# A change to a kernel

A Trainium2 kernel in raw Bass. Each change is traced through the code before it is run; then its result is given, and at the end why.

## The inputs

The reference program's inputs, by name, type and shape:

~~~text
x: float32 [8, 512, 512]
ctx_768: float32 [8, 77, 384]
L0_xattn_Wq: float32 [512, 512]
L0_xattn_Wk: float32 [384, 512]
L0_xattn_Wv: float32 [384, 512]
L0_xattn_Wo: float32 [512, 512]
L0_xattn_bo: float32 [512]
L0_ffn_clip_x: float32 [1]
L0_ffn_clip_down: float32 [1]
L0_ffn_w_gate: float32 [1408, 512]
L0_ffn_w_up: float32 [1408, 512]
L0_ffn_w_down: float32 [512, 1408]
~~~

## The kernel

This version passes the check below.

~~~python
import concourse.bass as bass
from concourse import mybir
from contextlib import ExitStack
class Chain:
    def __init__(self, nc, ctx):
        self.nc, self.ctx = nc, ctx
        self.sems, self.count = {}, {}
        self.queue = {k: [] for k in ("pe", "act", "dve", "pool", "sp")}
        self.seen = {k: {} for k in self.queue}
    def add(self, engine, fn, waits=(), sig=None, by=1):
        need = []
        for tok in waits:
            if tok is None:
                continue
            name, value = tok
            if self.seen[engine].get(name, 0) < value:
                self.seen[engine][name] = value
                need.append((self.sems[name], value))
        sem = None
        if sig is not None:
            if sig not in self.sems:
                self.sems[sig] = self.ctx.enter_context(self.nc.semaphore(sig))
                self.count[sig] = 0
            sem = self.sems[sig]
            self.count[sig] += by
        self.queue[engine].append((need, fn, sem, by))
        return (sig, self.count[sig]) if sig is not None else None
    def dma(self, engine, out, in_, waits, sig):
        f32, f32r = mybir.dt.float32, mybir.dt.float32r
        out, in_ = (v.bitcast(f32) if v.dtype == f32r else v for v in (out, in_))
        return self.add(engine, lambda e: e.dma_start(out, in_), waits, sig, 16)
    def run(self, engine, e):
        for need, fn, sem, by in self.queue[engine]:
            for s, v in need:
                e.wait_ge(s, v)
            ins = fn(e)
            if sem is not None:
                ins.then_inc(sem, by)
class Tokens(dict):
    def get(self, key):
        return None if isinstance(key, int) and key < 0 else self[key]
def block_kernel(nc, x, xT, ctxT, Wq, Wk, Wv, Wo, bo, clip_x, clip_h, w_gate, w_up, w_down, out):
    f32, f32r, bf16 = mybir.dt.float32, mybir.dt.float32r, mybir.dt.bfloat16
    ALU, ACT, AX = mybir.AluOpType, mybir.ActivationFunctionType, mybir.AxisListType
    NB, L, H, D, I = 8, 77, 8, 512, 1408
    NT, NI = 32, 11
    HL = H * L
    MAGIC = 12582912.0
    EPS = 1e-5
    DEPTH = 6
    ctx = ExitStack()
    with ctx:
        c = Chain(nc, ctx)
        add, dma = c.add, c.dma
        def sb(stack, name, shape, dt=f32):
            return stack.enter_context(nc.sbuf_tensor(name, shape, dt))
        def dram(name, shape, dt):
            return nc.dram_tensor(name, shape, dt, kind="Internal").ap()
        kd = dram("k_blocks", (NB, 128, 1232), f32)
        vd = dram("v_halves", (NB * L, 2, D), f32)
        x1d = dram("x1_rows", (NT, 128, D), f32)
        n2d = dram("n2_rows", (NT, 128, D), f32)
        wgud = dram("wgu_ints", (128, 4, 2 * I), bf16)
        wdd = dram("wd_ints", (128, NI, D), bf16)
        hd = dram("h_spill", (2, 128, NI * 512), f32)
        identF = sb(ctx, "identF", [128, 128])
        identB = sb(ctx, "identB", [128, 128], bf16)
        ones = sb(ctx, "ones", [128, 128])
        bob = sb(ctx, "bob", [128, D])
        sdb = sb(ctx, "sdb", [128, D])
        r8 = sb(ctx, "r8", [128, NT])
        va = sb(ctx, "va", [128, NT])
        vb = sb(ctx, "vb", [128, NT])
        r2 = sb(ctx, "r2", [128, NT])
        mr2 = sb(ctx, "mr2", [128, NT])
        mhalf = sb(ctx, "mhalf", [128, 1])
        magic = sb(ctx, "magic", [128, 1])
        amx = sb(ctx, "amx", [128, NT])
        hmx = sb(ctx, "hmx", [128, NB * NI])
        mv1 = sb(ctx, "mv1", [128, NT, 2])
        mv2 = sb(ctx, "mv2", [128, NT, 2])
        bn1 = sb(ctx, "bn1", [128, 2, 6])
        bn2 = sb(ctx, "bn2", [128, 2, 6])
        wmx = sb(ctx, "wmx", [128, 26])
        wsc = sb(ctx, "wsc", [128, 26])
        wiv = sb(ctx, "wiv", [128, 26])
        fsc = sb(ctx, "fsc", [128, 22])
        mx8 = sb(ctx, "mx8", [128, 2, H])
        sm8 = sb(ctx, "sm8", [128, 2, H])
        rs8 = sb(ctx, "rs8", [128, 2, H])
        clips = sb(ctx, "clips", [1, 2])
        sge = sb(ctx, "sge", [1, 2])
        sgp = sb(ctx, "sgp", [1, 2])
        sg = sb(ctx, "sg", [1, 2])
        warm = sb(ctx, "warm", [1, 2])
        gcol = sb(ctx, "gcol", [128, 2])
        gtop = sb(ctx, "gtop", [1, 2])
        gsc = sb(ctx, "gsc", [1, 2, 2])
        g2 = sb(ctx, "g2", [128, 2, 2])
        early = ExitStack()
        wqs = sb(early, "wqs", [128, 2, 4, D], f32r)
        xTr = sb(early, "xTr", [128, 4, 512])
        xTs = sb(early, "xTs", [128, 2, 4, 512], f32r)
        XR = 9
        xn = sb(early, "xn", [128, XR, D])
        wos = sb(early, "wos", [128, 2, 4, D], f32r)
        setup = ExitStack()
        wkr = sb(setup, "wkr", [128, 3, D])
        ctr = sb(setup, "ctr", [128, 3, NB * L])
        wks = sb(setup, "wks", [128, 2, 3, D], f32r)
        wqr = sb(setup, "wqr", [128, 4, D])
        wvr = sb(setup, "wvr", [128, 3, D])
        wor = sb(setup, "wor", [128, 4, D])
        cts = sb(setup, "cts", [128, 2, 3, NB * L], f32r)
        wvs = sb(setup, "wvs", [128, 2, 3, D], f32r)
        vst = sb(setup, "vst", [128, 2, 2, D], f32r)
        kst = sb(setup, "kst", [128, NB, 2, 4, 2 * L], f32r)
        setup.close()
        late = ExitStack()
        UR = 3
        P = sb(late, "P", [128, UR, 640])
        kbd = sb(late, "kbd", [128, 2, 2, 4, 2 * L], f32r)
        qs = sb(late, "qs", [128, 2, 2, 4, 512], f32r)
        RR = 3
        os_ = sb(late, "os", [128, 2, 4, 512], f32r)
        x1 = sb(late, "x1", [128, RR, D])
        n2 = sb(late, "n2", [128, RR, D])
        vbd = sb(late, "vbd", [128, 2, 8, 128], f32r)
        pts = sb(late, "pts", [128, 2, 5, 512], f32r)
        wraw = sb(late, "wraw", [128, 2, I])
        wint = sb(late, "wint", [128, I], bf16)
        wstg = sb(late, "wstg", [128, NI, 128], bf16)
        late.close()
        early.close()
        tail = ExitStack()
        wgu = sb(tail, "wgu", [128, 4 * 2 * I], bf16)
        n2b = sb(tail, "n2b", [128, 2, 4, D])
        qb = sb(tail, "qb", [128, 4, D], bf16)
        nT = sb(tail, "nT", [128, 2, 4, 512], bf16)
        SR = 3
        sil = sb(tail, "sil", [128, SR, 512])
        wd = sb(tail, "wd", [128, NI, D], bf16)
        h = sb(tail, "h", [128, DEPTH, NI, 512])
        tail.close()
        QO = ctx.enter_context(nc.psum_tensor("QO", [128, 1024], f32))
        SP = ctx.enter_context(nc.psum_tensor("SP", [128, 1024], f32))
        PTP = ctx.enter_context(nc.psum_tensor("PTP", [128, 1024], f32))
        WOP = ctx.enter_context(nc.psum_tensor("WOP", [128, 512], f32))
        MI = ctx.enter_context(nc.psum_tensor("MI", [128, 512], f32))
        state = {"use": 0, "lo": []}
        def three(ps, pairs):
            def fn(e):
                n = len(pairs)
                for i, (lh, ll, rh, rl) in enumerate(pairs):
                    e.matmul(ps, lh, rh, start=(i == 0), stop=False)
                    e.matmul(ps, lh, rl, start=False, stop=False)
                    m = e.matmul(ps, ll, rh, start=False, stop=(i == n - 1))
                return m
            return fn
        def qo_product(pairs_of, width, rows, waits, outs, out_waits):
            n = state["use"]
            state["use"] += 1
            bank = QO[0:rows, (n % 2) * 512:(n % 2) * 512 + width]
            free = state["lo"][n - 2] if n >= 2 else None
            t = add("pe", three(bank, pairs_of), [free, *waits], "qo_mm")
            for k, (view, hi, lo) in enumerate(outs(bank)):
                th = add("act", lambda e, a=hi, b=view: e.activation(a, b, ACT.Copy), [t, *out_waits],
                         "qo_hi")
                tl = add("dve", lambda e, a=lo, b=view, h_=hi: e.tensor_tensor(
                    a, b, h_.bitcast(f32), ALU.subtract), [th, *out_waits], "qo_lo")
                last = (th, tl)
            state["lo"].append(last[1])
            return last
        def copy(engine, dst, src, waits, sig):
            if engine == "act":
                return add("act", lambda e: e.activation(dst, src, ACT.Copy), waits, sig)
            return add(engine, lambda e: e.tensor_copy(dst, src), waits, sig)
        def less(engine, dst, a, b, waits, sig):
            return add(engine, lambda e: e.tensor_tensor(dst, a, b.bitcast(f32), ALU.subtract), waits, sig)
        t_wq = dma("sp", wqr[:, :, :], Wq.rearrange("(k p) n -> p k n", p=128), [], "ld_wq")
        t_ctx = dma("sp", ctr[:, :, :], ctxT.rearrange("(k p) n -> p k n", p=128), [], "ld_ctx")
        t_wk = dma("sp", wkr[:, :, :], Wk.rearrange("(k p) n -> p k n", p=128), [], "ld_wk")
        xT_v = xT.rearrange("(k p) n -> p k n", p=128)
        def load_xT(b, waits):
            return dma("sp", xTr[:, :, :], xT_v[:, :, b * 512:(b + 1) * 512], waits, "ld_xT")
        t_xT = {0: load_xT(0, [])}
        t_wv = dma("sp", wvr[:, :, :], Wv.rearrange("(k p) n -> p k n", p=128), [], "ld_wv")
        x_v = x.rearrange("(t p) d -> t p d", p=128)
        t_xn = Tokens()
        def load_xn(n, waits):
            t_xn[n] = dma("sp", xn[:, n % XR, :], x_v[n], waits, f"ld_xn{n % XR}")
        load_xn(0, [])
        t_wo = dma("sp", wor[:, :, :], Wo.rearrange("(k p) n -> p k n", p=128), [], "ld_wo")
        for n in range(1, 4):
            load_xn(n, [])
        t_bo = dma("sp", bob[:, :], bo.partition_broadcast(128), [], "ld_bo")
        dma("act", clips[0:1, 0:1], clip_x.rearrange("(a n) -> a n", a=1), [], "ld_clip")
        t_clip = dma("act", clips[0:1, 1:2], clip_h.rearrange("(a n) -> a n", a=1), [], "ld_clip")
        t_ones = add("pool", lambda e: e.memset(ones[:, :], 1.0), [], "c_one")
        t_kz = add("pool", lambda e: e.memset(kst[:, :, :, :, :].bitcast(f32), 0.0), [], "c_kz")
        t_mh = add("pool", lambda e: e.memset(mhalf[:, :], -0.5), [], "c_mh")
        t_mg = add("pool", lambda e: e.memset(magic[:, :], MAGIC), [], "c_mg")
        t_id = []
        for m in (identF, identB):
            t = add("pool", lambda e, m=m: e.memset(m[:, :], 0.0), [], "c_id")
            t_id.append(add("pool", lambda e, m=m: e.affine_select(
                out=m[:, :], in_=m[:, :], compare_op=ALU.not_equal, fill=1.0, base=0,
                pattern=[[-1, 128]], channel_multiplier=1), [t], "c_id"))
        t_idF, t_idB = t_id
        def colsum(e):
            for k in range(4):
                m = e.matmul(WOP[:, :], ones[:, :], wqr[:, k, :], start=(k == 0), stop=(k == 3))
            return m
        t_cs = add("pe", colsum, [t_ones, t_wq], "wq_sum")
        for k in range(3):
            t = copy("act", cts[:, 0, k, :], ctr[:, k, :], [t_ctx], "sp_hi")
            t_ctxl = less("dve", cts[:, 1, k, :], ctr[:, k, :], cts[:, 0, k, :], [t], "sp_lo")
        for k in range(3):
            t = copy("act", wks[:, 0, k, :], wkr[:, k, :], [t_wk], "sp_hi")
            t_wkl = less("dve", wks[:, 1, k, :], wkr[:, k, :], wks[:, 0, k, :], [t], "sp_lo")
        t_k = {}
        def k_part(half, j):
            s = slice(half * 308, half * 308 + 308)
            w = slice(j * 128, j * 128 + 128)
            b4 = slice(4 * half, 4 * half + 4)
            pairs = [(wks[:, 0, k, w], wks[:, 1, k, w], cts[:, 0, k, s], cts[:, 1, k, s])
                     for k in range(3)]
            last = qo_product(pairs, 308, 128, [t_ctxl, t_wkl], lambda bank: [
                (bank[64 * g:64 * g + 64, :].rearrange("p (b l) -> p b l", b=4),
                 kst[64 * g:64 * g + 64, b4, 0, j, L * g:L * g + L],
                 kst[64 * g:64 * g + 64, b4, 1, j, L * g:L * g + L]) for g in range(2)], [t_kz])
            if j == 3:
                for b0, b1 in ((0, 1), (1, 4)) if half == 0 else ((4, 8),):
                    t = dma("sp", kd[b0:b1].rearrange("b p n -> p b n"),
                            kst[:, b0:b1].rearrange("p b a j n -> p b (a j n)"), list(last), f"st_k{b0}")
                    for b in range(b0, b1):
                        t_k[b] = t
            return last[1]
        t_wql, t_xTs = [], {0: []}
        for m in range(8):
            if m < 4:
                t = add("dve", lambda e, k=m: e.scalar_tensor_tensor(
                    out=wqr[:, k, :], in0=WOP[:, :], scalar=-1.0 / D, in1=wqr[:, k, :],
                    op0=ALU.mult, op1=ALU.add), [t_cs], "wq_c")
            t_kl = k_part(m // 4, m % 4)
            if m < 4:
                t = copy("act", wqs[:, 0, m, :], wqr[:, m, :], [t], "sp_hi")
                t_wql = [less("pool", wqs[:, 1, m, :], wqr[:, m, :], wqs[:, 0, m, :], [t], "wq_lo")]
            elif m < 6:
                for k, eng in ((2 * (m - 4), "dve"), (2 * (m - 4) + 1, "pool")):
                    t = copy("act", xTs[:, 0, k, :], xTr[:, k, :], [t_xT[0]], "xT_hi")
                    t = less(eng, xTs[:, 1, k, :], xTr[:, k, :], xTs[:, 0, k, :], [t], "xT_lo_" + eng)
                    t_xTs[0] = t_xTs[0][-1:] + [t]
        t_c = ("wq_c", 4)
        t_v = Tokens()
        def v_rows(r):
            m = min(128, NB * L - r * 128)
            w = slice(r * 128, r * 128 + m)
            pairs = [(cts[:, 0, k, w], cts[:, 1, k, w], wvs[:, 0, k, :], wvs[:, 1, k, :])
                     for k in range(3)]
            last = qo_product(pairs, 512, m, [t_wvl, t_ctxl], lambda bank: [
                (bank, vst[0:m, r % 2, 0, :], vst[0:m, r % 2, 1, :])], [t_v.get(r - 2)])
            t_v[r] = dma("sp", vd[r * 128:r * 128 + m], vst[0:m, r % 2], list(last), f"st_v{r % 2}")
        t_qh, t_S, t_sub, t_PT, t_PV, t_pl, t_Wo = [Tokens() for _ in range(7)]
        t_kb, t_vb, t_exp, t_norm, t_r8, t_xb, t_x1, t_x1s, t_n2, t_n2s, t_am, t_mv2, t_r2 = [
            Tokens() for _ in range(13)]
        t_bn1, t_qlo, t_oss, t_st2, t_wmx, t_wsc = [Tokens() for _ in range(6)]
        def q_chunk(b, m):
            w = slice(m * 128, m * 128 + 128)
            pairs = [(wqs[:, 0, k, w], wqs[:, 1, k, w], xTs[:, 0, k, :], xTs[:, 1, k, :])
                     for k in range(4)]
            reuse = t_S.get(4 * (b - 2) + 3)
            last = qo_product(pairs, 512, 128, [*t_wql, *t_xTs[b]], lambda bank: [
                (bank, qs[:, b % 2, 0, m, :], qs[:, b % 2, 1, m, :])],
                [reuse, t_wkl, t_ctxl, *t_wql, t_wvl, t_wol])
            t_qlo[b] = last[1]
            t_qh[b, m] = ("qo_mm", c.count["qo_mm"])
        def load_kb(b):
            t_kb[b] = dma("sp", kbd[:, b % 2].rearrange("p a j n -> p (a j n)"), kd[b],
                          [t_k[b], t_S.get(4 * (b - 2) + 3), t_kl], f"ld_kb{b % 2}")
        BLOCKS = [(0, 0), (1, 0), (1, 1), (2, 1), (2, 2), (3, 2), (3, 3), (4, 3)]
        def load_vb(b):
            at = 0
            while at < HL:
                hh, l0, ch, p0 = at // L, at % L, at // 128, at % 128
                n = min(L - l0, 128 - p0)
                blk = BLOCKS.index((ch, hh // 2))
                t = dma("sp", vbd[p0:p0 + n, :, blk, (hh % 2) * 64:(hh % 2) * 64 + 64],
                        vd[b * L + l0:b * L + l0 + n, :, hh * 64:hh * 64 + 64],
                        [t_v[(b * L + L - 1) // 128], t_v[b * L // 128], t_PV.get(b - 1), t_vz], "ld_vb")
                at += n
            t_vb[b] = t
        def S(n):
            b, t = n // 4, n % 4
            w = slice(t * 128, t * 128 + 128)
            def fn(e):
                for j in range(4):
                    o = SP[:, (j // 2) * 512 + (j % 2) * 154:(j // 2) * 512 + (j % 2) * 154 + 154]
                    e.matmul(o, qs[:, b % 2, 0, j, w], kbd[:, b % 2, 0, j, :], start=(j % 2 == 0),
                             stop=False, skip_group_check=True)
                    e.matmul(o, qs[:, b % 2, 0, j, w], kbd[:, b % 2, 1, j, :], start=False,
                             stop=False, skip_group_check=True)
                    m = e.matmul(o, qs[:, b % 2, 1, j, w], kbd[:, b % 2, 0, j, :], start=False,
                                 stop=True, skip_group_check=True)
                return m
            t_S[n] = add("pe", fn, [t_qlo[b], t_kb[b], t_sub.get(n - 1)], "S_mm")
        S4 = SP[:, :].rearrange("p (a c) -> p a c", a=2)[:, :, 0:308].rearrange(
            "p a (h l) -> p a h l", h=4)
        t_mx, t_ag1, t_sum, t_rec = [Tokens() for _ in range(4)]
        def soft_max(n):
            mx = mx8[:, n % 2, :].rearrange("p (a h) -> p a h", a=2)
            t_mx[n] = add("dve", lambda e: e.reduce_max(mx, S4, AX.X), [t_S[n], t_sub.get(n - 2)],
                          "sm_max")
        def soft_sub(n):
            u = P[:, n % UR, 0:HL].rearrange("p (a h l) -> p a h l", a=2, h=4)
            mb = mx8[:, n % 2, :].rearrange("p (a h) -> p a h", a=2).unsqueeze(3).broadcast_to(
                [128, 2, 4, L])
            t_sub[n] = add("dve", lambda e: e.tensor_tensor(u, S4, mb, ALU.subtract),
                           [t_mx[n], t_PT.get(n - UR), t_kl], "sm_sub")
        def soft_exp(n):
            t_exp[n] = add("act", lambda e: e.activation(P[:, n % UR, 0:HL], P[:, n % UR, 0:HL], ACT.Exp,
                                                         scale=r8[:, n:n + 1]),
                           [t_sub[n], t_r8[n]], "sm_exp")
        def soft_sum(n):
            u = P[:, n % UR, 0:HL].rearrange("p (h l) -> p h l", h=H)
            t_sum[n] = add("dve", lambda e: e.reduce_sum(sm8[:, n % 2, :], u, AX.X), [t_exp[n]], "sm_sum")
        def soft_rec(n):
            t_rec[n] = add("dve", lambda e: e.reciprocal(rs8[:, n % 2, :], sm8[:, n % 2, :]),
                           [t_sum[n], t_norm.get(n - 2)], "sm_rec")
        def soft_norm(n):
            u = P[:, n % UR, 0:HL].rearrange("p (h l) -> p h l", h=H)
            rb = rs8[:, n % 2, :].unsqueeze(2).broadcast_to([128, H, L])
            t_norm[n] = add("pool", lambda e: e.tensor_tensor(u, u, rb, ALU.mult), [t_rec[n]], "sm_nrm")
        def PT(n):
            b, t = n // 4, n % 4
            def fn(e):
                for k in range(5):
                    m = e.transpose(PTP[:, k * 128:k * 128 + 128], P[:, n % UR, k * 128:k * 128 + 128],
                                    identF[:, :])
                return m
            t_PT[n] = add("pe", fn, [t_norm[n], t_pl.get(n - 1), t_pz, t_idF], "PT")
        def PT_halves(n):
            b, t = n // 4, n % 4
            src = PTP[:, 0:640].rearrange("p (k c) -> p k c", k=5)
            w = slice(t * 128, t * 128 + 128)
            th = copy("act", pts[:, 0, :, w], src, [t_PT[n], t_PV.get(b - 1), t_v[2], t_k[0], t_k[1], t_k[4]], "PT_hi")
            t_pl[n] = less("dve", pts[:, 1, :, w], src, pts[:, 0, :, w], [th], "PT_lo")
        def PV(b, j):
            pairs = [(vbd[:, 0, i, :], vbd[:, 1, i, :], pts[:, 0, ch, :], pts[:, 1, ch, :])
                     for i, (ch, jj) in enumerate(BLOCKS) if jj == j]
            last = qo_product(pairs, 512, 128, [t_pl[4 * b + 3], t_vb[b]], lambda bank: [
                (bank, os_[:, 0, j, :], os_[:, 1, j, :])], [t_Wo.get(4 * b - 1)] + t_flat)
            t_oss[b, j] = last[1]
            t_PV[b] = ("qo_mm", c.count["qo_mm"])
        def wo_bank(n):
            return {28: SP[:, 0:512], 29: SP[:, 512:1024], 31: PTP[:, 0:512]}.get(n, WOP[:, :])
        def wo(n):
            b, t = n // 4, n % 4
            w = slice(t * 128, t * 128 + 128)
            free = t_x1.get(n - 1) if n < 28 else (t_sub[31], None, t_x1[27], t_pl[31])[n - 28]
            for j in range(4):
                def fn(e, j=j):
                    e.matmul(wo_bank(n), os_[:, 0, j, w], wos[:, 0, j, :], start=(j == 0), stop=False)
                    e.matmul(wo_bank(n), os_[:, 0, j, w], wos[:, 1, j, :], start=False, stop=False)
                    return e.matmul(wo_bank(n), os_[:, 1, j, w], wos[:, 0, j, :], start=False,
                                    stop=(j == 3))
                t_Wo[n] = add("pe", fn, [t_oss[b, j], t_wol, free, t_c], "Wo_mm")
        def first_stats(n):
            t_bn1[n] = add("dve", lambda e: e.bn_stats(out=bn1[:, n % 2, :], in_=xn[:, n % XR, :]),
                           [t_xn[n]], "st1")
        def first_aggr(n):
            t_ag1[n] = add("dve", lambda e: e.bn_aggr(out=mv1[:, n, :], in_=bn1[:, n % 2, :]),
                           [t_bn1[n]], "ag1")
        def first_scale(n):
            t1 = add("pool", lambda e: e.tensor_scalar(va[:, n:n + 1], mv1[:, n, 1:2], EPS, 64.0,
                                                       ALU.add, ALU.mult), [t_ag1[n]], "va")
            t_r8[n] = add("pool", lambda e: e.tensor_tensor(r8[:, n:n + 1], va[:, n:n + 1], mhalf[:, :],
                                                            ALU.pow), [t1, t_mh], "r8")
        def first_bias(n):
            t_xb[n] = add("pool", lambda e: e.tensor_tensor(xn[:, n % XR, :], xn[:, n % XR, :],
                                                            bob[:, :], ALU.add), [t_bn1[n], t_bo], "xb")
        def residual(n):
            k = n % RR
            t_x1[n] = add("dve", lambda e: e.tensor_tensor(x1[:, k, :], wo_bank(n), xn[:, n % XR, :],
                                                           ALU.add),
                          [t_Wo[n], t_xb[n], t_x1s.get(n - RR), t_n2.get(n - RR)] + t_flat, "x1")
            t_x1s[n] = dma("sp", x1d[n], x1[:, k, :], [t_x1[n]], f"st_x1_{k}")
        def second_stats(n):
            t_st2[n] = add("dve", lambda e: e.bn_stats(out=bn2[:, n % 2, :], in_=x1[:, n % RR, :]),
                           [t_x1[n]], "st2")
        def second_aggr(n):
            t_mv2[n] = add("dve", lambda e: e.bn_aggr(out=mv2[:, n, :], in_=bn2[:, n % 2, :]), [t_st2[n]],
                           "ag2")
        def second_scale(n):
            t1 = add("pool", lambda e: e.tensor_scalar(vb[:, n:n + 1], mv2[:, n, 1:2], EPS, 1.0,
                                                       ALU.add, ALU.mult), [t_mv2[n]], "vb")
            t2 = add("pool", lambda e: e.tensor_tensor(r2[:, n:n + 1], vb[:, n:n + 1], mhalf[:, :],
                                                       ALU.pow), [t1, t_mh], "r2")
            t_r2[n] = add("pool", lambda e: e.tensor_scalar(mr2[:, n:n + 1], mv2[:, n, 0:1],
                                                            r2[:, n:n + 1], -1.0, ALU.mult, ALU.mult),
                          [t2], "mr2")
        def normed(n):
            k = n % RR
            t_n2[n] = add("act", lambda e: e.activation(n2[:, k, :], x1[:, k, :], ACT.Identity,
                                                        bias=mr2[:, n:n + 1], scale=r2[:, n:n + 1]),
                          [t_r2[n], t_n2s.get(n - RR), t_am.get(n - RR)], "n2")
            t_n2s[n] = dma("sp", n2d[n], n2[:, k, :], [t_n2[n]], f"st_n2_{k}")
        def largest(n):
            t_am[n] = add("dve", lambda e: e.tensor_reduce(amx[:, n:n + 1], n2[:, n % RR, :], AX.X,
                                                           ALU.max, apply_absolute_value=True),
                          [t_n2[n]], "amx")
        t_xhs = {}
        def split_hi(b, k):
            t_xhs[b, k] = copy("act", xTs[:, 0, k, :], xTr[:, k, :], [t_xT[b], t_qh[b - 1, 3]], "xT_hi")
        def split_lo(b, k):
            t_xTs[b] = [less("pool", xTs[:, 1, k, :], xTr[:, k, :], xTs[:, 0, k, :], [t_xhs[b, k]],
                             "xT_lo_pool")]
        wg_v = w_gate.rearrange("(r p) n -> r p n", p=128)
        wu_v = w_up.rearrange("(r p) n -> r p n", p=128)
        wd_v = w_down.rearrange("(r p) n -> r p n", p=128)
        t_wr, t_wy, t_wb, t_wt, t_we, t_ws, t_wiv = [Tokens() for _ in range(7)]
        t_we["last"] = t_ws["last"] = None
        def w_row(i):
            return (wg_v[i], 4) if i < 11 else (wu_v[i - 11], 4) if i < 22 else (wd_v[i - 22], NI)
        def w_load(i):
            src, n = w_row(i)
            t_wr[i] = dma("sp", wraw[:, i % 2, 0:n * 128], src, [t_wb.get(i - 2), t_k[0], t_k[1], t_k[4]],
                          f"ld_w{i % 2}")
        def w_top(i):
            v = wraw[:, i % 2, 0:w_row(i)[1] * 128]
            t_wmx[i] = add("dve", lambda e: e.tensor_reduce(wmx[:, i:i + 1], v, AX.X, ALU.max,
                                                            apply_absolute_value=True), [t_wr[i]], "w_mx")
        def w_scale(i):
            t_wsc[i] = add("dve", lambda e: e.tensor_scalar_mul(wsc[:, i:i + 1], wmx[:, i:i + 1],
                                                                1.0 / 127.0), [t_wmx[i]], "w_sc")
        def w_inverse(i):
            t_wiv[i] = add("dve", lambda e: e.reciprocal(wiv[:, i:i + 1], wsc[:, i:i + 1]), [t_wsc[i]],
                           "w_iv")
        def w_round(i):
            n = w_row(i)[1]
            v = wraw[:, i % 2, 0:n * 128]
            t_wy[i] = add("act", lambda e: e.activation(v, v, ACT.Identity, bias=magic[:, :],
                                                        scale=wiv[:, i:i + 1]), [t_wiv[i], t_mg], "w_y")
            t_wb[i] = add("pool", lambda e: e.tensor_scalar(wint[:, 0:n * 128], v, -MAGIC, 1.0, ALU.add,
                                                            ALU.mult), [t_wy[i], t_wt.get(i - 1)], "w_int")
        MIb = MI[:, :].bitcast(bf16)
        def w_turn(i, part):
            n = w_row(i)[1]
            k0, k1 = 8 * part, min(n, 8 * part + 8)
            def fn(e):
                for k in range(k0, k1):
                    m = e.transpose(MIb[:, (k - k0) * 128:(k - k0) * 128 + 128],
                                    wint[:, k * 128:k * 128 + 128], identB[:, :])
                return m
            t_wt[i] = add("pe", fn, [t_wb[i], t_idB, t_we.get("last")], "w_tr")
            t_we["last"] = add("act", lambda e: e.activation(
                wstg[:, k0:k1, :], MIb[:, 0:(k1 - k0) * 128].rearrange("p (k c) -> p k c", c=128),
                ACT.Copy), [t_wt[i], t_ws.get("last")], "w_ev")
            if k1 == n:
                dst = (wgud[:, :, i * 128:i * 128 + 128] if i < 22
                       else wdd[:, :, (i - 22) * 128:(i - 21) * 128])
                t_ws["last"] = dma("sp", dst, wstg[:, 0:n, :], [t_we["last"]], "st_w")
        for k in range(3):
            t = copy("act", wvs[:, 0, k, :], wvr[:, k, :], [t_wv], "wv_hi")
            t_wvl = less("dve", wvs[:, 1, k, :], wvr[:, k, :], wvs[:, 0, k, :], [t], "wv_lo")
        first_stats(0)
        first_aggr(0)
        first_scale(0)
        t_woh = copy("act", wos[:, 0], wor[:, :, :], [t_wo], "wo_hi")
        t_wol = None
        for m in range(4):
            q_chunk(0, m)
            if m in (1, 2):
                first_stats(m)
                first_aggr(m)
                first_scale(m)
        t_wol = less("pool", wos[:, 1], wor[:, :, :], wos[:, 0], [t_woh], "wo_lo")
        for n in range(3):
            first_bias(n)
        t_pz = add("pool", lambda e: e.memset(P[:, :, HL:640], 0.0), [t_kl], "c_pz")
        load_kb(0)
        t_xT[1] = load_xT(1, t_xTs[0])
        S(0)
        soft_max(0)
        soft_sub(0)
        soft_exp(0)
        soft_sum(0)
        soft_rec(0)
        v_rows(0)
        soft_norm(0)
        load_kb(1)
        v_rows(1)
        for k in range(4):
            split_hi(1, k)
            split_lo(1, k)
        v_rows(2)
        t_sge = add("act", lambda e: e.activation(sge[:, :], clips[:, :], ACT.Exp, scale=-1.0),
                    [t_clip], "sg_e")
        t_sg = add("dve", lambda e: e.tensor_scalar_add(sgp[:, :], sge[:, :], 1.0), [t_sge], "sg_p")
        t_sg = add("dve", lambda e: e.reciprocal(sg[:, :], sgp[:, :]), [t_sg], "sg")
        def attend(s):
            b, t = s // 4, s % 4
            on = {"s": s + 1 < NT, "x": s + 3 < NT, "wo": s >= 5, "n2": s >= 6, "w": 1 <= s < 27,
                  "turn": 2 <= s < 28, "pv": t == 0 and b >= 1}
            two = s >= 24 and on["turn"]
            def when(key, fn, *args):
                if on[key]:
                    fn(*args)
            def x_in():
                if s + 4 < NT:
                    load_xn(s + 4, [t_x1.get(s + 4 - XR)])
            if s < 26:
                w_load(s)
            if t == 0 and b + 2 < NB:
                t_xT[b + 2] = load_xT(b + 2, t_xTs[b + 1])
            if t == 0:
                when("n2", normed, s - 6)
                when("x", first_stats, s + 3)
                when("w", w_top, s - 1)
                when("x", first_aggr, s + 3)
                when("w", w_scale, s - 1)
                when("x", first_scale, s + 3)
                when("wo", wo, s - 5)
                when("wo", residual, s - 5)
                x_in()
                when("w", w_inverse, s - 1)
                when("wo", second_stats, s - 5)
                when("pv", PV, b - 1, 0)
                when("wo", second_aggr, s - 5)
                when("wo", second_scale, s - 5)
                if two:
                    w_turn(s - 2, 0)
                when("pv", PV, b - 1, 1)
                when("s", S, s + 1)
                when("s", soft_max, s + 1)
                when("s", soft_sub, s + 1)
                when("s", soft_exp, s + 1)
                when("pv", PV, b - 1, 2)
                PT(s)
                when("n2", largest, s - 6)
                when("s", soft_sum, s + 1)
                when("s", soft_rec, s + 1)
                when("pv", PV, b - 1, 3)
                if 1 <= b < NB:
                    load_vb(b)
                if 1 <= b and b + 1 < NB:
                    load_kb(b + 1)
                PT_halves(s)
            else:
                when("n2", normed, s - 6)
                when("s", S, s + 1)
                when("s", soft_max, s + 1)
                when("s", soft_sub, s + 1)
                when("s", soft_exp, s + 1)
                when("n2", largest, s - 6)
                when("w", w_top, s - 1)
                when("s", soft_sum, s + 1)
                when("w", w_scale, s - 1)
                when("s", soft_rec, s + 1)
                when("w", w_inverse, s - 1)
                if two:
                    w_turn(s - 2, 0)
                if b + 1 < NB and t < 3:
                    q_chunk(b + 1, t)
                    if t == 2:
                        q_chunk(b + 1, 3)
                when("wo", wo, s - 5)
                when("wo", residual, s - 5)
                x_in()
                when("x", first_stats, s + 3)
                when("wo", second_stats, s - 5)
                if t == 2 and b + 2 < NB:
                    for k in range(4):
                        split_hi(b + 2, k)
                PT(s)
                PT_halves(s)
                when("x", first_aggr, s + 3)
                when("wo", second_aggr, s - 5)
            if s == 0:
                v_rows(3)
            if s == 1:
                v_rows(4)
            when("s", soft_norm, s + 1)
            if t == 2 and b + 2 < NB:
                split_lo(b + 2, 0)
                split_lo(b + 2, 1)
            if t != 0:
                when("wo", second_scale, s - 5)
                when("x", first_scale, s + 3)
            when("x", first_bias, s + 3)
            if on["turn"]:
                w_turn(s - 2, 1 if two else 0)
            if on["w"]:
                w_round(s - 1)
            if t == 2 and b + 2 < NB:
                split_lo(b + 2, 2)
                split_lo(b + 2, 3)
            if t == 3 and b + 2 < NB:
                q_chunk(b + 2, 0)
            if s == 0:
                q_chunk(1, 0)
        for s in range(32):
            attend(s)
            if s == 1:
                gone = [t_v[4], t_v[3]]
                t_flat = [t_v[4], t_v[3], t_wol, ("qo_mm", c.count["qo_mm"])]
                t_vz = add("pool", lambda e: e.memset(vbd[:, :, :, :].bitcast(f32), 0.0),
                           gone + [t_k[0], t_k[1], t_k[4]], "c_vz")
                load_vb(0)
            if s == 28:
                for r in range(4):
                    dgt = wraw[:, 0, r * 128:r * 128 + 128]
                    t = add("dve", lambda e, r=r, dgt=dgt: e.tensor_scalar_mul(
                        dgt, identF[:, :], wsc[:, 22 + r:23 + r]),
                        [t_idF, t_wsc[25], t_wb[24], t_wb[25]], "dg")
                def spread(e):
                    for r in range(4):
                        m = e.matmul(MI[:, r * 128:r * 128 + 128], ones[:, :],
                                     wraw[:, 0, r * 128:r * 128 + 128], start=True, stop=True)
                    return m
                t = add("pe", spread, [t, t_we["last"]], "sd_mm")
                t_sdb = copy("dve", sdb[:, :], MI[:, :], [t], "sdb")
            if s == 31:
                gone = [t_S[31], *t_xTs[7], ("st_w", c.count["st_w"])]
                t_wgu = dma("sp", wgu[:, :], wgud.rearrange("p k n -> p (k n)"), gone, "ld_wgu")
        wo(27)
        normed(26)
        residual(27)
        second_stats(27)
        largest(26)
        PV(7, 0)
        second_aggr(27)
        second_scale(27)
        PV(7, 1)
        PV(7, 2)
        PV(7, 3)
        for n in range(28, NT):
            wo(n)
            normed(n - 1)
            residual(n)
            second_stats(n)
            if n > 28:
                largest(n - 2)
            second_aggr(n)
            second_scale(n)
        largest(30)
        normed(31)
        largest(31)
        add("act", lambda e: e.activation(warm[:, :], sge[:, :], ACT.Silu), [t_sge], "warm")
        def whole_scale(which, src, waits):
            a = add("dve", lambda e: e.reduce_max(gcol[:, which:which + 1], src, AX.X), waits, "g_col")
            a = add("pe", lambda e: e.transpose(MI[0:1, 0:128], gcol[:, which:which + 1], identF[:, :]),
                    [a, t_sdb], "g_tr")
            a = add("dve", lambda e: e.reduce_max(gtop[:, which:which + 1], MI[0:1, 0:128], AX.X),
                    [a], "g_top")
            a = add("dve", lambda e: e.tensor_scalar(gsc[:, which, 0:1], gtop[:, which:which + 1],
                                                     sg[:, which:which + 1], 1.0 / 127.0, ALU.mult,
                                                     ALU.mult), [a, t_sg], "g_s")
            a = add("dve", lambda e: e.reciprocal(gsc[:, which, 1:2], gsc[:, which, 0:1]), [a], "g_s")
            a = add("pe", lambda e: e.matmul(MI[:, 256:258], ones[0:1, :], gsc[:, which, :],
                                             start=True, stop=True), [a], "g_mm")
            return copy("dve", g2[:, which, :], MI[:, 256:258], [a], "g_out")
        t_nl = {}
        def load_n2(b, waits):
            for tt in range(4):
                t_nl[b, tt] = dma("sp", n2b[:, b % 2, tt, :], n2d[4 * b + tt], waits, f"ld_n2b{b % 2}{tt}")
        for b in range(2):
            load_n2(b, [t_S[31], *t_xTs[7]] + [t_n2s[4 * b + tt] for tt in range(4)])
        t_g1 = whole_scale(0, amx[:, :], [("amx", c.count["amx"])])
        t_fs = add("dve", lambda e: e.tensor_scalar_mul(fsc[:, :], wsc[:, 0:22], g2[:, 0, 0:1]),
                   [t_g1], "fsc")
        flown = [t_x1s[n] for n in range(28, 32)] + [t_n2s[n] for n in range(28, 32)]
        t_wdl = dma("sp", wd[:, :, :], wdd, flown + [t_g1, t_sdb, ("st_w", c.count["st_w"])], "ld_wd")
        PB = PTP[:, :].bitcast(bf16)
        t_q1, t_q2, t_qt, t_nT, t_g, t_u, t_sil, t_h, t_hm = [Tokens() for _ in range(9)]
        t_qd = Tokens()
        def quant(b, tt):
            n = 4 * b + tt
            v = n2b[:, b % 2, tt, :]
            if b == 0 and tt % 2 == 0:
                a = add("dve", lambda e: e.tensor_scalar(v, v, g2[:, 0, 1:2], MAGIC, ALU.mult, ALU.add),
                        [t_nl[b, tt], t_g1], "x_y0")
            else:
                a = add("act", lambda e: e.activation(v, v, ACT.Identity, bias=magic[:, :],
                                                      scale=g2[:, 0, 1:2]), [t_nl[b, tt], t_g1], "x_y")
            a = add("dve", lambda e: e.tensor_scalar(qb[:, tt, :], v, -MAGIC, 127.0, ALU.add, ALU.min),
                    [a, t_qt.get(n - 4)] + flown, "x_q")
            t_q1[n] = a
            t_qd[n] = add("dve", lambda e: e.tensor_scalar_max(qb[:, tt, :], qb[:, tt, :], -128.0),
                          [a], "x_q2")
        def turn(b, tt, engine="act"):
            n = 4 * b + tt
            def fn(e):
                for k in range(4):
                    m = e.transpose(PB[:, (n % 2) * 1024 + k * 128:(n % 2) * 1024 + k * 128 + 128],
                                    qb[:, tt, k * 128:k * 128 + 128], identB[:, :])
                return m
            t_qt[n] = add("pe", fn, [t_qd[n], t_nT.get(n - 2)], "x_tr")
            t_nT[n] = copy(engine, nT[:, b % 2, :, tt * 128:tt * 128 + 128],
                           PB[:, (n % 2) * 1024:(n % 2) * 1024 + 512].rearrange("p (k c) -> p k c", k=4),
                           [t_qt[n], t_u.get((b - 2) * NI + NI - 1)] + flown,
                           "x_T_" + engine)
        def ffn(b, ic):
            n = b * NI + ic
            wv_ = wgu[:, :].rearrange("p (k n) -> p k n", k=4)
            gp = QO[:, (n % 2) * 512:(n % 2) * 512 + 512]
            up = SP[:, (n % 2) * 512:(n % 2) * 512 + 512]
            def prod(ps, col):
                def fn(e):
                    for k in range(4):
                        m = e.matmul(ps, wv_[:, k, col:col + 128], nT[:, b % 2, k, :], start=(k == 0),
                                     stop=(k == 3))
                    return m
                return fn
            t_g[n] = add("pe", prod(gp, ic * 128), [t_nT[4 * b + 2], t_nT[4 * b + 3], t_wgu, t_sil.get(n - 2)], "g_mm1")
            t_u[n] = add("pe", prod(up, I + ic * 128), [t_h.get(n - 2)], "u_mm")
            t_sil[n] = add("act", lambda e: e.activation(sil[:, n % SR, :], gp, ACT.Silu,
                                                         scale=fsc[:, ic:ic + 1]),
                           [t_g[n], t_fs, t_h.get(n - SR)] + flown, "silu")
            hv = h[:, b % DEPTH, ic, :]
            t_h[n] = add("dve", lambda e: e.scalar_tensor_tensor(
                out=hv, in0=up, scalar=fsc[:, 11 + ic:12 + ic], in1=sil[:, n % SR, :], op0=ALU.mult,
                op1=ALU.mult), [t_u[n], t_sil[n], t_sp.get(b - DEPTH)], "h")
            t_hm[n] = add("dve", lambda e: e.tensor_reduce(hmx[:, n:n + 1], hv, AX.X, ALU.max,
                                                           apply_absolute_value=True), [t_h[n]], "hmx")
        t_sp = Tokens()
        for tt in range(4):
            quant(0, tt)
        for tt in range(4):
            turn(0, tt, ("dve", "act")[tt % 2])
        for b in range(NB):
            for ic in range(NI):
                ffn(b, ic)
                if b + 1 < NB and ic in (0, 2, 4, 6):
                    quant(b + 1, ic // 2)
                if b + 1 < NB and ic in (3, 5, 7, 9):
                    turn(b + 1, (ic - 3) // 2)
            if b + 2 < NB:
                load_n2(b + 2, [t_q1[4 * b + 3]] + [t_n2s[4 * (b + 2) + tt] for tt in range(4)])
            if b < 2:
                t_sp[b] = dma("sp", hd[b], h[:, b, :, :].rearrange("p k n -> p (k n)"),
                              [t_h[b * NI + NI - 1]], f"st_h{b}")
        t_g2 = whole_scale(1, hmx[:, :], [("hmx", c.count["hmx"])])
        t_sds = add("dve", lambda e: e.tensor_scalar_mul(sdb[:, :], sdb[:, :], g2[:, 1, 0:1]),
                    [t_g2, t_sdb], "sds")
        hq = wgu[:, :].rearrange("p (r k n) -> p r k n", r=2, k=NI)
        xo = n2b[:, :, :, :].rearrange("p a t n -> p (a t) n")
        out_v = out.rearrange("(t p) d -> t p d", p=128)
        order = [2, 3, 4, 5, 6, 7, 0, 1]
        where = {b: b % DEPTH for b in range(2, 8)}
        where[0], where[1] = 2, 3
        t_back, t_hy, t_hq, t_dn, t_om, t_oa, t_xl1, t_os = [Tokens() for _ in range(8)]
        def load_x1(m):
            n = 4 * order[m // 4] + m % 4
            t_xl1[m] = dma("sp", xo[:, m % 4, :], x1d[n],
                           [t_oa.get(m - 4), t_x1s[n], t_q1[31]], f"ld_x1b{m % 4}")
        for m in range(4):
            load_x1(m)
        parts_of, done = {}, {}
        def quant_h(i, p):
            b = order[i]
            k0, k1 = parts_of[i][p]
            hv = h[:, where[b], k0:k1, :]
            qv = hq[:, i % 2, k0:k1, :]
            a = add("act", lambda e: e.activation(hv, hv, ACT.Identity, bias=magic[:, :],
                                                  scale=g2[:, 1, 1:2]),
                    [t_g2] + ([t_back[b]] if b < 2 else []), "h_y")
            a = add("dve", lambda e: e.tensor_scalar(qv, hv, -MAGIC, 127.0, ALU.add, ALU.min),
                    [a, t_dn.get(4 * (i - 2) + 3)], "h_q")
            done[i, p] = add("dve", lambda e: e.tensor_scalar_max(qv, qv, -128.0), [a], "h_q2")
            if p == len(parts_of[i]) - 1 and i in (0, 1):
                t_back[i] = dma("sp", h[:, where[i], :, :].rearrange("p k n -> p (k n)"), hd[i],
                                [a, t_sp[i]], f"ld_h{i}")
        def down(i, tt):
            m = 4 * i + tt
            n = 4 * order[i] + tt
            ps = (QO, SP)[(m % 4) // 2][:, (m % 2) * 512:(m % 2) * 512 + 512]
            for p, (k0, k1) in enumerate(parts_of[i]):
                def fn(e, k0=k0, k1=k1):
                    for k in range(k0, k1):
                        mm = e.matmul(ps, hq[:, i % 2, k, tt * 128:tt * 128 + 128], wd[:, k, :],
                                      start=(k == 0), stop=(k == NI - 1))
                    return mm
                t_dn[m] = add("pe", fn, [done[i, p], t_wdl, t_om.get(m - 4)], "dn_mm")
            so = 4 + m % 4
            t_om[m] = add("dve", lambda e: e.tensor_tensor(xo[:, so, :], ps, sdb[:, :], ALU.mult),
                          [t_dn[m], t_sds, t_os.get(m - 4), t_q1[31]], "o_m")
            t_oa[m] = add("pool", lambda e: e.tensor_tensor(xo[:, so, :], xo[:, so, :], xo[:, m % 4, :],
                                                            ALU.add), [t_om[m], t_xl1[m]], "o_a")
            t_os[m] = dma("sp", out_v[n], xo[:, so, :], [t_oa[m]], f"st_o{m % 4}")
            if m + 4 < NT:
                load_x1(m + 4)
        for i in range(NB):
            parts_of[i] = [(0, 1), (1, 3), (3, 5), (5, 8), (8, 11)] if i == 0 else [(0, 3), (3, 6), (6, 9),
                                                                                  (9, 11)]
        for p in range(5):
            quant_h(0, p)
        for i in range(NB):
            for tt in range(4):
                if i + 1 < NB:
                    quant_h(i + 1, tt)
                down(i, tt)
        every = [(k, v) for k, v in c.count.items() if k.startswith("st_")]
        c.add("sp", lambda e: None, every)
        block = ctx.enter_context(nc.Block())
        @block.sync
        def _(e):
            c.run("sp", e)
        @block.gpsimd
        def _(e):
            c.run("pool", e)
        @block.scalar
        def _(e):
            c.run("act", e)
        @block.vector
        def _(e):
            c.run("dve", e)
        @block.tensor
        def _(e):
            c.run("pe", e)
def kernel(**inputs):
    import numpy as np
    import concourse.bacc as bacc
    from concourse import mybir as mb
    from concourse.bass_utils import run_bass_kernel_spmd as launch
    x = np.ascontiguousarray(inputs["x"]).reshape(4096, 512)
    ctx = np.ascontiguousarray(inputs["ctx_768"]).reshape(616, 384)
    arrays = {
        "in_x": x,
        "in_xT": np.ascontiguousarray(x.T),
        "in_ctxT": np.ascontiguousarray(ctx.T),
    }
    for name in ("xattn_Wq", "xattn_Wk", "xattn_Wv", "xattn_Wo", "xattn_bo", "ffn_clip_x", "ffn_clip_down",
                 "ffn_w_gate", "ffn_w_up", "ffn_w_down"):
        arrays["in_" + name] = np.ascontiguousarray(inputs["L0_" + name])
    nc = bacc.Bacc("TRN2", target_bir_lowering=False, num_devices=1)
    args = [nc.dram_tensor(k, a.shape, mb.dt.from_np(a.dtype), kind="ExternalInput").ap()
            for k, a in arrays.items()]
    args.append(nc.dram_tensor("out_0", (4096, 512), mb.dt.float32, kind="ExternalOutput").ap())
    block_kernel(nc, *args)
    r = launch(nc, [arrays], core_ids=[0])
    return r.results[0]["out_0"].reshape(8, 512, 512)
~~~

## The check

Each version is built for the chip and then run in the instruction-level simulator with its race detector on. The run must end, and the outputs must be finite and agree with the reference within bounds. A version can fail by a data race, a semaphore race, a deadlock, NaN or inf, wrong values, a read of memory that it has not written, or a refusal by the build. The simulator fills memory that was never written with NaN and refuses most reads of bytes that still belong to an earlier tile.

## Change 1, to the kernel above

~~~diff
--- before.py
+++ after.py
@@ -444,22 +444,26 @@
             t_wb[i] = add("pool", lambda e: e.tensor_scalar(wint[:, 0:n * 128], v, -MAGIC, 1.0, ALU.add,
                                                             ALU.mult), [t_wy[i], t_wt.get(i - 1)], "w_int")
         MIb = MI[:, :].bitcast(bf16)
-        def w_turn(i, part):
-            n = w_row(i)[1]
-            k0, k1 = 8 * part, min(n, 8 * part + 8)
+        PTb = PTP[:, :].bitcast(bf16)
+        def w_turn(i, n):
+            nb = w_row(i)[1]
+            dst = [(MIb if k < 8 else PTb)[:, (k if k < 8 else k + 2) * 128:][:, 0:128] for k in range(nb)]
             def fn(e):
-                for k in range(k0, k1):
-                    m = e.transpose(MIb[:, (k - k0) * 128:(k - k0) * 128 + 128],
-                                    wint[:, k * 128:k * 128 + 128], identB[:, :])
+                for k in range(nb):
+                    m = e.transpose(dst[k], wint[:, k * 128:k * 128 + 128], identB[:, :])
                 return m
-            t_wt[i] = add("pe", fn, [t_wb[i], t_idB, t_we.get("last")], "w_tr")
-            t_we["last"] = add("act", lambda e: e.activation(
-                wstg[:, k0:k1, :], MIb[:, 0:(k1 - k0) * 128].rearrange("p (k c) -> p k c", c=128),
-                ACT.Copy), [t_wt[i], t_ws.get("last")], "w_ev")
-            if k1 == n:
-                dst = (wgud[:, :, i * 128:i * 128 + 128] if i < 22
-                       else wdd[:, :, (i - 22) * 128:(i - 21) * 128])
-                t_ws["last"] = dma("sp", dst, wstg[:, 0:n, :], [t_we["last"]], "st_w")
+            t_wt[i] = add("pe", fn, [t_wb[i], t_idB, t_we.get("last")] + ([t_pl[n - 1]] if nb > 8 else []),
+                          "w_tr")
+        def w_out(i, n):
+            nb = w_row(i)[1]
+            for src, k0, k1, t in ((PTb[:, 1280:1664], 8, nb, t_PT.get(n) if nb > 8 else None),
+                                   (MIb[:, 0:1024], 0, min(nb, 8), None)):
+                if k0 < k1:
+                    t_we["last"] = add("act", lambda e, src=src, k0=k0, k1=k1: e.activation(
+                        wstg[:, k0:k1, :], src[:, 0:(k1 - k0) * 128].rearrange("p (k c) -> p k c", c=128),
+                        ACT.Copy), [t_wt[i], t, t_ws.get("last")], "w_ev")
+            out_ = wgud[:, :, i * 128:i * 128 + 128] if i < 22 else wdd[:, :, (i - 22) * 128:(i - 21) * 128]
+            t_ws["last"] = dma("sp", out_, wstg[:, 0:nb, :], [t_we["last"]], "st_w")
         for k in range(3):
             t = copy("act", wvs[:, 0, k, :], wvr[:, k, :], [t_wv], "wv_hi")
             t_wvl = less("dve", wvs[:, 1, k, :], wvr[:, k, :], wvs[:, 0, k, :], [t], "wv_lo")
@@ -500,9 +504,9 @@
         t_sg = add("dve", lambda e: e.reciprocal(sg[:, :], sgp[:, :]), [t_sg], "sg")
         def attend(s):
             b, t = s // 4, s % 4
-            on = {"s": s + 1 < NT, "x": s + 3 < NT, "wo": s >= 5, "n2": s >= 6, "w": 1 <= s < 27,
+            on = {"s": s + 1 < NT, "x": s + 3 < NT, "wo": s >= 5, "n2": s >= 6, "am": s >= 7, "w": 1 <= s < 27,
                   "turn": 2 <= s < 28, "pv": t == 0 and b >= 1}
-            two = s >= 24 and on["turn"]
+            big = s - 2 >= 22 and on["turn"]
             def when(key, fn, *args):
                 if on[key]:
                     fn(*args)
@@ -514,7 +518,6 @@
             if t == 0 and b + 2 < NB:
                 t_xT[b + 2] = load_xT(b + 2, t_xTs[b + 1])
             if t == 0:
-                when("n2", normed, s - 6)
                 when("x", first_stats, s + 3)
                 when("w", w_top, s - 1)
                 when("x", first_aggr, s + 3)
@@ -528,16 +531,16 @@
                 when("pv", PV, b - 1, 0)
                 when("wo", second_aggr, s - 5)
                 when("wo", second_scale, s - 5)
-                if two:
-                    w_turn(s - 2, 0)
                 when("pv", PV, b - 1, 1)
                 when("s", S, s + 1)
                 when("s", soft_max, s + 1)
                 when("s", soft_sub, s + 1)
                 when("s", soft_exp, s + 1)
                 when("pv", PV, b - 1, 2)
+                if big:
+                    w_turn(s - 2, s)
                 PT(s)
-                when("n2", largest, s - 6)
+                when("am", largest, s - 7)
                 when("s", soft_sum, s + 1)
                 when("s", soft_rec, s + 1)
                 when("pv", PV, b - 1, 3)
@@ -545,21 +548,20 @@
                     load_vb(b)
                 if 1 <= b and b + 1 < NB:
                     load_kb(b + 1)
+                if big:
+                    w_out(s - 2, s)
                 PT_halves(s)
             else:
-                when("n2", normed, s - 6)
                 when("s", S, s + 1)
                 when("s", soft_max, s + 1)
                 when("s", soft_sub, s + 1)
                 when("s", soft_exp, s + 1)
-                when("n2", largest, s - 6)
+                when("am", largest, s - 7)
                 when("w", w_top, s - 1)
                 when("s", soft_sum, s + 1)
                 when("w", w_scale, s - 1)
                 when("s", soft_rec, s + 1)
                 when("w", w_inverse, s - 1)
-                if two:
-                    w_turn(s - 2, 0)
                 if b + 1 < NB and t < 3:
                     q_chunk(b + 1, t)
                     if t == 2:
@@ -572,29 +574,39 @@
                 if t == 2 and b + 2 < NB:
                     for k in range(4):
                         split_hi(b + 2, k)
+                if big:
+                    w_turn(s - 2, s)
                 PT(s)
+                if big:
+                    w_out(s - 2, s)
                 PT_halves(s)
                 when("x", first_aggr, s + 3)
                 when("wo", second_aggr, s - 5)
+            when("n2", normed, s - 6)
             if s == 0:
                 v_rows(3)
             if s == 1:
                 v_rows(4)
             when("s", soft_norm, s + 1)
-            if t == 2 and b + 2 < NB:
+            more = t == 2 and b + 2 < NB
+            if on["turn"] and not big:
+                w_turn(s - 2, s)
+                w_out(s - 2, s)
+            if more:
                 split_lo(b + 2, 0)
                 split_lo(b + 2, 1)
-            if t != 0:
+            else:
+                if t != 0:
+                    when("wo", second_scale, s - 5)
+                    when("x", first_scale, s + 3)
+                when("x", first_bias, s + 3)
+            when("w", w_round, s - 1)
+            if more:
+                split_lo(b + 2, 2)
+                split_lo(b + 2, 3)
                 when("wo", second_scale, s - 5)
                 when("x", first_scale, s + 3)
-            when("x", first_bias, s + 3)
-            if on["turn"]:
-                w_turn(s - 2, 1 if two else 0)
-            if on["w"]:
-                w_round(s - 1)
-            if t == 2 and b + 2 < NB:
-                split_lo(b + 2, 2)
-                split_lo(b + 2, 3)
+                when("x", first_bias, s + 3)
             if t == 3 and b + 2 < NB:
                 q_chunk(b + 2, 0)
             if s == 0:
@@ -627,6 +639,7 @@
         normed(26)
         residual(27)
         second_stats(27)
+        largest(25)
         largest(26)
         PV(7, 0)
         second_aggr(27)
~~~

### Trace

1. Hunks in order.
- `w_turn(i, n)` transposes all `nb` blocks at once. Blocks 0..7 go to `MI`, blocks 8..10 to `PTb` column (k+2)*128. It gains the wait `t_pl[n-1]`. New `w_out` makes up to two ACT copies into `wstg` (`w_ev`) and the store (`st_w`).
- `on["am"]` is s>=7; `big` is s in 24..27.
- `normed(s-6)` moves from the start of the step to after the branch; `largest(s-6)` becomes `largest(s-7)`.
- For big steps the order is `w_turn`, `PT(s)`, `w_out`, `PT_halves(s)`.
- The tail of `attend` is reordered: the small turn comes earlier; on `more` steps `second_scale`, `first_scale`, `first_bias` come after `w_round` and the `split_lo` calls.
- `largest(25)` is added after the loop.

2. PTP geometry. `PTP` is [128,1024] fp32, two banks. `PTb` has 2048 bf16 columns. k=8,9,10 give columns 1280, 1408, 1536, ending at 1664, bytes 2560..3328, bank 1. `PT` writes fp32 columns 0..640, bytes 0..2560; block 4 (bytes 2048..2560) is in bank 1 too. The bytes are disjoint, the bank is shared. `src=PTb[:,1280:1664]` sliced to 3*128=384 matches `wstg[:, 8:11]`. For `MI`, k<8 gives columns 0..1024, one bank. Each transpose has even length, an aligned start and stays in one bank. None accumulates, so cleared written-bits change no value.

3. Bank 1 of PTP: can two engines meet there? The Trainium skill, "PSUM — Partial Sum Buffer", states that two engines on one bank and quadrant collide even at different addresses, reads against reads included. Accessors at s=24 (i=22):
- PE `w_turn(22,24)` waits `t_pl[23]`. That DVE op waited `PT_hi` of 23, so both readers of the previous tile are complete. It also waits `t_we["last"]`, the last copy of `w_out(21)`.
- PE `PT(24)` waits `t_pl.get(23)`. The previous ACT read of PTb (from s=25 on, `w_out(s-3)`) was covered by the `t_we["last"]` wait of `w_turn`, which stands earlier on the PE queue: the later `w_ev` count includes the PTb copy.
- ACT PTb copy waits `t_wt[22]` and `t_PT.get(24)`, so both PE writes are complete.
- ACT `PT_hi(24)` follows on the same engine, a read after a read.
- DVE `PT_lo(24)` waits `th`. The PTb copy precedes `PT_hi` on the ACT queue, which the same page calls strict FIFO, and the increment sits on `PT_hi` itself and fires at its completion; the MI copy also lies between them. The DVE read therefore starts after the ACT reads of that bank.
- At s=27 the last `w_out(25)` precedes `PT_halves(27)`; `PT(28)` waits `t_pl[27]`, which waited `PT_hi(27)`, behind the PTb copy. `wo(31)` into `PTP[:,0:512]` waits `t_pl[31]`.
The shared bank is serialised on every trip.

4. `MI` and `wstg`. `w_turn(i)` overwrites `MI` after `t_we["last"]`, which is the MI copy of i-1 since MI is second in the tuple. For nb=4, the first entry has k0=8, k1=4 and is skipped. Both copies wait `t_ws["last"]`, the store of i-1, before writing `wstg`. The store waits the second `w_ev` value, and the count includes the first. `st_w` has one DMA in flight at a time, since the copies feeding the next store wait for the previous one. `spread` at s=28 waits `t_we["last"]`, the MI copy of i=25. The lambda binds `src`, `k0`, `k1` by default argument; `out_` is evaluated at once.

5. `wint`. `w_round(s-1)` waits `t_wt.get(s-2)`. That token is set earlier in the same step: for small turns just above `w_round`, for big ones before `PT`. It is now one PE group covering all 11 blocks. `w_turn(s-2)` needs `t_wb[s-2]`, set in step s-1. Turns cover i=0..25 for s=2..27; rounds cover i=0..25 for s=1..26.

6. `normed` and `largest` tokens. `normed(s-6)` needs `t_r2[s-6]`, from `second_scale((s-1)-5)` in step s-1, so it exists whichever branch placed it. `t_am.get(n-3)` = `t_am[s-9]` comes from step s-2: at s=9 `t_am[0]` from s=7; at s=6,7,8 the index is negative and gives None. `largest(s-7)` needs `t_n2[s-7]` from the end of step s-1: s=7 uses `normed(0)` from s=6. In the loop `largest` covers 0..24; after it 25, 26, then 27..29 (n=29..31), 30, 31. All 32 `amx` columns are written once.

7. Ring `x1` (RR=3). `residual(s-5)` waits `t_n2.get(s-8)`, set at the end of step s-2. `normed(s-6)` reads slot (s-6)%3; the next writer is `residual(s-3)` in step s+2, which waits `t_n2[s-6]`. After the loop `residual(27)` waits `t_n2[24]` from s=30, and `residual(28)` waits `t_n2[25]` from s=31. Ring `n2`: `normed(n)` waits `t_am[n-3]` and `t_n2s[n-3]`; `normed(28)` needs `t_am[25]`, which the added `largest(25)` supplies; `largest(25)` reads slot 1 before `normed(28)` may overwrite it.

8. Moved Pool work. On `more` steps (s=2,6,..,22) `first_scale(s+3)` still follows `first_aggr(s+3)` of the same step. `t_r8[s+3]` is first needed by `soft_exp` in step s+2, `t_xb[s+3]` by `residual` in step s+8. Each Pool op carries its own waits (`t1`, `t2`, `t_bn1`). For s=26, 30, `more` is false and the else branch runs with t=2. For t=0 the else branch runs only `first_bias`, the scales having run in the t==0 block. Every n is covered once.

9. DVE neighbours after `largest` moved one step. `bn1`, `bn2`: `first_stats(n)` overwrites the slot that `first_aggr(n-2)` read a step or more earlier; the DVE order among these is unchanged. `soft_sum(n)` rewrites `sm8` read by `soft_rec(n-2)`; it waits `t_exp[n]`, and earlier DVE waits apply as before: `largest` still stands at the same spot, with a different wait (`n2`) that ordered nothing for `sm8`. Removing `normed` from the step start removes an early ACT wait on `mr2`, `st_n2`, `amx`. `soft_exp` has its own `t_r8`, `t_sub`; `split_hi` has `t_xT`, `t_qh`; `PT_hi` lists its own. None relied on those three.

10. Deadlock. Every wait names a token created earlier in Python order, and each queue runs in that order, so the earliest unfinished instruction always has its waits met. Counts are monotone per semaphore, with `w_ev` incremented only by ACT and `w_tr` only by PE.

11. Aliased SBUF. `wint`, `wstg`, `wraw` are first written behind `w_load`, which waits `t_k[...]`, through the chain `t_wr`, `t_wb`, `t_wt`; unchanged. `n2` is first written at s=6 behind `t_r2[0]`, behind `residual(0)` with `t_flat`. `ld_wgu` waits the full `st_w` count, 26*16=416. No allocation changes.

12. Weighing. No fault follows from the steps. The riskiest new access is the ACT read of `PTb[:,1280:1664]` in the bank shared with `PT` block 4. Against PE it is closed by `t_PT.get(n)` and `t_pl[n-1]`; against DVE `PT_lo` it is closed by `[th]` with the FIFO ACT queue, the only link resting on queue order. The forecast is a pass, with a bank-conflict report on that link as the remaining risk.

Verdict before the run: it passes the check (chance of passing: 80 in 100).

### Result

The version passed the check.

## Why change 1 passed

A near version failed with a data race:

~~~text
PsumBankConflict: PSUM bank conflict (core 0): Activation READ(PTP) and the earlier PE WRITE(PTP) both use PSUM bank 5, partitions 0-31, and nothing orders them: the earlier instruction is PE instruction #1389 and engine Activation is only synchronized with PE instructions through #1378.
Prior Instruction I-6192 :  PE Matmult out=[dt.bfloat16@PTP_set+1536:[[2048, 128], [1, 128]]] in=[dt.bfloat16@identB_set:[[128, 128], [1, 128]], dt.bfloat16@wint_set+1280:[[1408, 128], [1, 128]]] start_tensor_calc=True stop_tensor_calc=True is_transpose=True tile_size=(128, 128) tile_position=(0, 0)  update:S[w_tr]++1
[cut]
~~~

From that version to this one:

~~~diff
--- before.py
+++ after.py
@@ -446,19 +446,23 @@
         MIb = MI[:, :].bitcast(bf16)
         PTb = PTP[:, :].bitcast(bf16)
-        def w_turn(i):
-            n = w_row(i)[1]
-            dst = [(MIb if k < 8 else PTb)[:, (k if k < 8 else k + 2) * 128:][:, 0:128] for k in range(n)]
+        def w_turn(i, n):
+            nb = w_row(i)[1]
+            dst = [(MIb if k < 8 else PTb)[:, (k if k < 8 else k + 2) * 128:][:, 0:128] for k in range(nb)]
             def fn(e):
-                for k in range(n):
+                for k in range(nb):
                     m = e.transpose(dst[k], wint[:, k * 128:k * 128 + 128], identB[:, :])
                 return m
-            t_wt[i] = add("pe", fn, [t_wb[i], t_idB, t_we.get("last")], "w_tr")
-            for src, k0, k1 in ((MIb[:, 0:1024], 0, min(n, 8)), (PTb[:, 1280:1664], 8, n)):
+            t_wt[i] = add("pe", fn, [t_wb[i], t_idB, t_we.get("last")] + ([t_pl[n - 1]] if nb > 8 else []),
+                          "w_tr")
+        def w_out(i, n):
+            nb = w_row(i)[1]
+            for src, k0, k1, t in ((PTb[:, 1280:1664], 8, nb, t_PT.get(n) if nb > 8 else None),
+                                   (MIb[:, 0:1024], 0, min(nb, 8), None)):
                 if k0 < k1:
                     t_we["last"] = add("act", lambda e, src=src, k0=k0, k1=k1: e.activation(
                         wstg[:, k0:k1, :], src[:, 0:(k1 - k0) * 128].rearrange("p (k c) -> p k c", c=128),
-                        ACT.Copy), [t_wt[i], t_ws.get("last")], "w_ev")
+                        ACT.Copy), [t_wt[i], t, t_ws.get("last")], "w_ev")
             out_ = wgud[:, :, i * 128:i * 128 + 128] if i < 22 else wdd[:, :, (i - 22) * 128:(i - 21) * 128]
-            t_ws["last"] = dma("sp", out_, wstg[:, 0:n, :], [t_we["last"]], "st_w")
+            t_ws["last"] = dma("sp", out_, wstg[:, 0:nb, :], [t_we["last"]], "st_w")
         for k in range(3):
             t = copy("act", wvs[:, 0, k, :], wvr[:, k, :], [t_wv], "wv_hi")
@@ -503,4 +507,5 @@
             on = {"s": s + 1 < NT, "x": s + 3 < NT, "wo": s >= 5, "n2": s >= 6, "am": s >= 7, "w": 1 <= s < 27,
                   "turn": 2 <= s < 28, "pv": t == 0 and b >= 1}
+            big = s - 2 >= 22 and on["turn"]
             def when(key, fn, *args):
                 if on[key]:
@@ -533,4 +538,6 @@
                 when("s", soft_exp, s + 1)
                 when("pv", PV, b - 1, 2)
+                if big:
+                    w_turn(s - 2, s)
                 PT(s)
                 when("am", largest, s - 7)
@@ -542,4 +549,6 @@
                 if 1 <= b and b + 1 < NB:
                     load_kb(b + 1)
+                if big:
+                    w_out(s - 2, s)
                 PT_halves(s)
             else:
@@ -566,5 +575,9 @@
                     for k in range(4):
                         split_hi(b + 2, k)
+                if big:
+                    w_turn(s - 2, s)
                 PT(s)
+                if big:
+                    w_out(s - 2, s)
                 PT_halves(s)
                 when("x", first_aggr, s + 3)
@@ -577,6 +590,7 @@
             when("s", soft_norm, s + 1)
             more = t == 2 and b + 2 < NB
-            if on["turn"]:
-                w_turn(s - 2)
+            if on["turn"] and not big:
+                w_turn(s - 2, s)
+                w_out(s - 2, s)
             if more:
                 split_lo(b + 2, 0)
~~~

The weak place is the second bank of `PTP`. Blocks k=8,9,10 land at `PTb` columns 1280..1664, bytes 2560..3328, and `PT` block 4 fills bytes 2048..2560 of the same bank. The deciding rule is in the Trainium skill, "PSUM — Partial Sum Buffer": two engines on one bank and quadrant collide even at different addresses. The message applies it.

In the near version `w_turn(s - 2)` stood after `PT_halves(s)` and waited only on `[t_wb[i], t_idB, t_we.get("last")]`. I-6192 is its k=10 transpose (`wint_set+1280` into `PTP_set+1536`). The Activation read is not printed. It is likely `PT_hi` of the same step, which waits `t_PT[n]`, an earlier PE instruction, while the transpose waits for nothing after it.

Here `if big: w_turn(s - 2, s)` precedes `PT(s)`. The same page says matmuls complete in program order, so `t_PT[n]` also covers these transposes for `PT_hi`. `t_pl[n - 1]` holds them behind the previous tile's ACT and DVE readers. `t_PT.get(n)` keeps the `PTb` copy behind `PT`'s write to that bank. `PT_lo` waits `[th]`, issued after that copy on the FIFO ACT queue. The original kernel needed none of this, since its turns used only `MI`. Nothing was run on the chip.

The trace in hindsight. The forecast was right. Step 3 decided it: it closed the shared bank with `t_pl[23]`, `t_PT.get(24)` and `[th]`. It did not spell out the likely pair of the near version, `PT_hi` against the `w_turn` transposes, which is closed by `w_turn` standing before `PT(s)`.

Step 12 is false in "the only link resting on queue order". `PT(s)` after the previous `PTb` copy also rests on it, through the wait of `w_turn` earlier on the PE queue or `PT_hi` later on the ACT queue. `PT_hi` after the transposes likewise rests on queue order: on the PE queue through `t_PT[n]`, or on the ACT queue behind the `PTb` copy, which waits `t_wt[i]`. No step rested on left-out lines. The pass settles, for the simulator only, the doubt about `PT_lo` behind `[th]`.

To carry over. When a change puts new PE output into unused columns of a PSUM bank that another loop stage already reads, list every engine's access to that bank per step. Check that each new write waits for the previous readers and that each new read waits for the other PE writes there.
